# Transformer layers with cross-attention, mixture-of-experts feed-forward and causal latent attention

A Trainium2 kernel in raw Bass, and a series of changes to it. Each change is traced through the code, then its result is given.

The kernel keeps the token stream `x` in SBUF and runs several attention and expert stages on it, with one `Queue` per engine and one `Lane` per DMA stream counting marks on semaphores. A `fence` waits for every queue and lane except an optional spare lane, passes a barrier, clears the used semaphores and restarts the counts, so each loop trip counts from zero. In `latent_block`, `q` and `k` heads go through DRAM scratch and return into `heads`, two heads per trip of a 16-trip loop. Each trip takes causal row maxima on `V`, transposes them through PSUM bank 7, loads their negatives as a ninth row beside the queries, and lets a matmul against a row of ones subtract them. `A` then exponentiates the masked scores from banks 4 to 6 into `expT`, and `weigh` multiplies them with `values`, whose ninth column of ones yields the softmax denominators.

## The inputs

The reference program's inputs, by name, type and shape:

~~~text
x: float32 [2, 1024, 256]
ctx_1024: float32 [2, 77, 256]
fside_BxSxS2_0: float32 [2, 1024, 77]
mask_Bx1xSxS2_ff0: float32 [2, 1, 1024, 77]
mask_Bx1x1xS2_ff0: float32 [2, 1, 1, 77]
mask_Bx1xSxS2_ik1: int32 [2, 1, 1024, 77]
g_xattn: float32 [4]
g_ffn: float32 [4]
L0_xattn_wq: float32 [256, 16, 64]
L0_xattn_wk: float32 [256, 16, 64]
L0_xattn_wv: float32 [256, 16, 64]
L0_xattn_wo: float32 [16, 64, 256]
L0_ffn_qweights: int32 [6, 256, 256]
L0_ffn_scales: float32 [6, 256, 16]
L0_ffn_biases: float32 [6, 256]
L0_ffn_lora_a: float32 [6, 32, 256]
L0_ffn_lora_b: float32 [6, 256, 32]
L0_ffn_ln_gamma: float32 [3, 256]
L0_ffn_ln_beta: float32 [3, 256]
L1_xattn_Wq: float32 [4, 256, 16, 64]
L1_xattn_Wk: float32 [4, 256, 16, 64]
L1_xattn_Wv: float32 [4, 256, 16, 64]
L1_xattn_Wo: float32 [4, 16, 64, 256]
L1_xattn_Wth: float32 [4, 1, 32]
L1_xattn_bth: float32 [4, 32]
L1_xattn_Wto: float32 [4, 32, 1]
L1_xattn_bto: float32 [4, 1]
L1_xattn_Wf1: float32 [4, 256, 1024]
L1_xattn_bf1: float32 [4, 1024]
L1_xattn_Wf2: float32 [4, 1024, 256]
L1_xattn_bf2: float32 [4, 256]
L1_ffn_gate_w: float32 [8, 256]
L1_ffn_gate_b: float32 [8]
L1_ffn_rms_w: float32 [8]
L1_ffn_w1: float32 [8, 256, 512]
L1_ffn_b1: float32 [8, 512]
L1_ffn_w2: float32 [8, 512, 256]
L1_ffn_b2: float32 [8, 256]
L2_xattn_Wv: float32 [16, 16]
L2_xattn_Wk: float32 [16, 16]
L2_xattn_Wq: float32 [16, 16]
L2_xattn_Wo: float32 [256, 256]
L2_xattn_bo: float32 [256]
L2_ffn_gate_w: float32 [256, 8]
L2_ffn_sh_gate: float32 [256, 512]
L2_ffn_sh_up: float32 [256, 512]
L2_ffn_sh_down: float32 [512, 256]
L2_ffn_rt_gate: float32 [8, 256, 512]
L2_ffn_rt_up: float32 [8, 256, 512]
L2_ffn_rt_down: float32 [8, 512, 256]
L3_xattn_Wq: float32 [256, 256]
L3_xattn_bq: float32 [256]
L3_xattn_Wk: float32 [256, 256]
L3_xattn_bk: float32 [256]
L3_xattn_Wv: float32 [256, 256]
L3_xattn_bv: float32 [256]
L3_xattn_Wo: float32 [256, 256]
L3_xattn_bo: float32 [256]
L3_ffn_g1: float32 [256]
L3_ffn_g2: float32 [256]
L3_ffn_w_down: float32 [256, 128]
L3_ffn_wq: float32 [128, 128]
L3_ffn_wk: float32 [128, 128]
L3_ffn_wv: float32 [128, 128]
L3_ffn_w_up: float32 [128, 256]
L3_ffn_router_w: float32 [256, 8]
L3_ffn_w1: float32 [8, 256, 512]
L3_ffn_w2: float32 [8, 512, 256]
L3_ffn_w3: float32 [8, 256, 512]
~~~

## The kernel

This version passes the check below. Parts that the changes do not touch are left out, as marked.

~~~python
from contextlib import ExitStack
import numpy as np
import concourse.bass as bass
from concourse import mybir
from concourse.alu_op_type import AluOpType as ALU
F32 = mybir.dt.float32
I32 = mybir.dt.int32
ACT = mybir.ActivationFunctionType
AX = mybir.AxisListType
P = 128
B, S, D = 2, 1024, 256
KD = D // P
TB = S // P
NT = B * TB
H, S2 = 16, 77
HK = H * S2
CH = -(-HK // P)
LASTROWS = HK - (CH - 1) * P
HE = H * 64
NTE = HE // P
PAIR = 2 * S2
VPAD = P + PAIR + P
CTX = B * S2
E, F = 8, 512
FC = F // P
GRP = 512
TG = GRP // P
NG = NT // TG
NEG = -1.0e30
BANK = 512
HD3 = 8
STOP = None
class Queue:
    def __init__(self, eng, sem, step=1):
        self.eng, self.sem, self.step, self.count, self.seen = eng, sem, step, 0, {}
    def wait(self, *marks):
        for mark in marks:
            if mark is None:
                continue
            queue, value = mark
            if self.seen.get(id(queue), 0) < value:
                self.eng.wait_ge(queue.sem, value)
                self.seen[id(queue)] = value
    def mark(self, ins):
        ins.then_inc(self.sem, self.step)
        self.count += self.step
        return (self, self.count)
    def last(self):
        return (self, self.count) if self.count else None
    def __call__(self, build, *after):
        self.wait(self.last(), *after)
        return self.mark(build(self.eng))
class Lane(Queue):
    def __init__(self, sem):
        super().__init__(None, sem, 16)
def program(nc, a, out):
    with ExitStack() as ctx:
        build(nc, ctx, a, out)
def build(nc, ctx, a, out):
    def sb(name, shape, dt=F32):
        return ctx.enter_context(nc.sbuf_tensor(name, shape, dt))
    def sem(name):
        return ctx.enter_context(nc.semaphore(name))
    def scratch(name, shape):
        return nc.dram_tensor(name, shape, F32, kind="Internal").ap()
    PE = Queue(nc.tensor, sem("pe_done"))
    V = Queue(nc.vector, sem("vector_done"))
    A = Queue(nc.scalar, sem("scalar_done"))
    G = Queue(nc.gpsimd, sem("gpsimd_done"))
    SP = Queue(nc.sync, sem("sync_unused"))
    dma_lanes = dma_a, dma_b, dma_c, dma_d, dma_e, dma_f = [Lane(sem(f"dma_{n}_landed")) for n in "abcdef"]
    lanes = [PE, V, A, G, *dma_lanes]
    def load(lane, dst, src, *after, columns=False):
        SP.wait(*after)
        return lane.mark(SP.eng.dma_start(dst, src, allow_slow_non_contiguous=columns))
    ahead = dma_f
    def fence(spare=None):
        for lane in dma_lanes:
            if lane is not spare:
                SP.wait(lane.last())
        for q in (PE, V, A, G):
            q.wait(q.last())
        nc.all_engine_barrier()
        for q in lanes:
            if q.count and q is not spare:
                nc.vector.sem_clear(q.sem)
        nc.all_engine_barrier()
        for q in lanes:
            if q is not spare:
                q.count = 0
        for q in (PE, V, A, G, SP):
            q.seen = {}
    x = sb("x", [P, NT, D])
    inner = sb("inner", [P, NT, D])
    Kt = sb("Kt", [P, B, KD, HK])
    Vt = sb("Vt", [P, B, CH, D])
    weights = sb("weights", [P, 4 * 2048])
    prep = sb("prep", [P, 2048 + NTE * B * PAIR + B * NTE * VPAD])
    shared = sb("shared", [P, 2 * HK + 2 * CH * P])
    prob = shared[:, 0:2 * HK].rearrange("p (n c) -> p n c", n=2)
    probT = shared[:, 2 * HK:].rearrange("p (n c m) -> p n c m", n=2, c=CH)
    xnT = shared[:, 0:KD * NT * P].rearrange("p (k n) -> p k n", k=KD)
    bias = sb("bias", [P, NT, S2])
    ctxT = sb("ctxT", [P, KD, CTX])
    ident = sb("ident", [P, P])
    block = sb("block", [P, 8])
    ones = sb("ones", [P, P])
    small = sb("small", [P, 1024])
    bn6 = sb("bn6", [P, NT, 6])
    meanvar = sb("meanvar", [P, NT, 2])
    rstd = sb("rstd", [P, NT])
    gates = sb("gates", [P, NT, E])
    tanh_g = sb("tanh_g", [P, 8])
    xn = sb("xn", [P, 2, D])
    xnTt = sb("xnTt", [P, 2, KD, P])
    qTt = sb("qTt", [P, 2, KD, P])
    row = sb("row", [P, 2, 64])
    tmp = sb("tmp", [P, 2, D])
    psum = ctx.enter_context(nc.psum_tensor("psum", [P, 8, BANK], F32))
    flat = psum[:, :, :].rearrange("p b c -> p (b c)")
    sT = inner[:, :, :].rearrange("p t d -> p (t d)").rearrange("p (k n) -> p k n", k=KD)
    def bcast(src, n):
        return src.rearrange("(o n) -> o n", o=1).to_broadcast([P, n])
    fside = sb("fside", [P, NT, S2])
    for bt in range(B):
        load(dma_a, x[:, bt * TB:(bt + 1) * TB, :], a["x"][bt].rearrange("(t p) d -> p t d", p=P))
    graw = small[:, 0:8]
    load(dma_b, graw[:, 0:4], bcast(a["g_xattn"], 4))
    load(dma_b, graw[:, 4:8], bcast(a["g_ffn"], 4))
    ctx_rows = prep[:, 0:2 * D].rearrange("p (k d) -> p k d", k=2)
    ctx_flat = a["ctx_1024"].rearrange("b s d -> (b s) d")
    load(dma_b, ctx_rows[:, 0, :], ctx_flat[0:P])
    load(dma_b, ctx_rows[0:CTX - P, 1, :], ctx_flat[P:CTX])
    load(dma_c, fside[:, :, :], a["fside_BxSxS2_0"].rearrange("b (t p) s -> p (b t) s", p=P))
    G(lambda e: e.memset(ones[:, :], 1.0))
    G(lambda e: e.affine_select(out=ident[:, :], in_=ones[:, :], compare_op=ALU.is_equal, fill=0.0,
                                base=0, pattern=[[-1, P]], channel_multiplier=1))
    G(lambda e: e.affine_select(out=block[:, :], in_=ones[:, 0:8], compare_op=ALU.is_ge, fill=0.0,
                                base=0, pattern=[[-16, 8]], channel_multiplier=1))
    const = G(lambda e: e.affine_select(out=block[:, :], in_=block[:, :], compare_op=ALU.is_ge,
                                        fill=0.0, base=15, pattern=[[16, 8]], channel_multiplier=-1))
    A(lambda e: e.activation(tanh_g[:, :], graw, ACT.Tanh), dma_b.last())
    PE.wait(const, dma_b.last())
    for k in range(KD):
# ... lines 145 to 149 left out
    def statistics(src, inside=None, outside=None):
        for t in range(NT):
            V.wait(V.last())
            V.mark(nc.vector.bn_stats(bn6[:, t, :], src[:, t, :]))
        V.wait(V.last())
        for t in range(NT):
            V.mark(nc.vector.bn_aggr(meanvar[:, t, :], bn6[:, t, :]))
        reciprocal_root(meanvar[:, :, 1], inside, outside)
    def reciprocal_root(var, inside, outside):
        V(lambda e: e.tensor_scalar(rstd[:, :], var, inside or 0.0, None, ALU.add))
        r = A(lambda e: e.activation(rstd[:, :], rstd[:, :], ACT.Sqrt), V.last())
        V.wait(r)
        if outside:
            V(lambda e: e.tensor_scalar(rstd[:, :], rstd[:, :], outside, None, ALU.add))
        V(lambda e: e.reciprocal(rstd[:, :], rstd[:, :]))
    def normalise(dst, src, t, *after):
        return V(lambda e: e.tensor_scalar(dst, src[:, t, :], meanvar[:, t, 0:1], rstd[:, bass.ds(t, 1)],
                                           ALU.subtract, ALU.mult), *after)
    def turn(src, dst_psum, *after):
        PE.wait(*after)
        for k in range(KD):
            ins = nc.tensor.transpose(dst_psum[:, k * P:(k + 1) * P], src[:, k * P:(k + 1) * P],
                                      ident[:, :])
        return PE.mark(ins)
    class Ring:
        def __init__(self, banks):
            self.banks, self.free, self.n = banks, [None] * len(banks), -1
        def take(self):
            self.n = (self.n + 1) % len(self.banks)
            return self.banks[self.n], self.free[self.n]
        def give(self, mark):
            self.free[self.n] = mark
# ... lines 182 to 185 left out
    def clear_expanded():
        half = prep.shape[1] // 2
        G(lambda e: e.memset(prep[:, 0:half], 0.0))
        V(lambda e: e.memset(prep[:, half:], 0.0))
        fence()
    def prepare_wide(wq, wk, wv, wo, filler):
# ... lines 192 to 235 left out
        for bt in range(B):
            for c in range(0, CH, 2):
                bank, free = ring.take()
                PE.wait(lo, free)
                for i in range(2):
                    pairs = [t for t in range(NTE) if t * PAIR < (c + i + 1) * P and (t + 1) * PAIR > (c + i) * P]
                    for t in pairs:
                        at = (c + i) * P - t * PAIR + P
                        ins = nc.tensor.matmul(psum[:, bank, i * D:(i + 1) * D], vexp[:, bt, t, at:at + P], Wo[:, t, :],
                                               start=(t == pairs[0]), stop=(t == pairs[-1]))
                m = PE.mark(ins)
                ring.give(V(lambda e: e.tensor_copy(Vt[:, bt, c:c + 2, :].rearrange("p c d -> p (c d)"), psum[:, bank, :]), m))
                filler()
    def prepare_narrow(kT_of, vT_of, wo_turned, wo_after, kv_bias):
# ... lines 250 to 253 left out
        for g in range(KD):
# ... lines 255 to 261 left out
            for h in range(8):
                V(lambda e: e.tensor_scalar(Kt[:, :, g, h * S2:(h + 1) * S2],
                                            kc[:, g, :].rearrange("p (b c) -> p b c", b=B),
                                            block[:, h:h + 1], None, ALU.mult))
                at = (g * 8 + h) * S2
                V(lambda e: e.tensor_scalar(vexp16[:, :, g, at:at + S2],
                                            vc[:, g, :].rearrange("p (b c) -> p b c", b=B),
                                            block[:, h:h + 1], None, ALU.mult), zeroed)
        expanded = V.last()
        for bt in range(B):
            for c in range(CH):
# ... lines 273 to 279 left out
                m = PE.mark(ins)
                ring.give(A(lambda e: e.copy(Vt[0:rows, bt, c, :], psum[0:rows, bank, 0:D]), m))
    WIDE = [[(n * BANK, min(BANK, HK - n * BANK), [(0, n * BANK), (1, n * BANK)])] for n in range(3)]
    HALF = 8 * S2
    NARROW = [[(0, BANK, [(0, 0)])],
              [(BANK, HALF - BANK, [(0, BANK)]), (HALF, 2 * BANK - HALF, [(1, 0)])],
              [(2 * BANK, HK - 2 * BANK, [(1, 2 * BANK - HALF)])]]
    def attention(stream, pieces, scale, biased, gate, project=None, out_bias=None):
        with nc.Fori(0, B) as bt:
# ... lines 289 to 295 left out
            def normal(t):
                return normalise(xn[:, t % 2, :], stream, bt * TB + t, xn_read[t % 2])
            def turned(t, n):
                par = t % 2
                so = flat[:, (6 + par) * BANK:(6 + par) * BANK + D]
                tr = turn(xn[:, par, :], so, n, xt_read[par])
                xn_read[par] = tr
                cp = A(lambda e: e.copy(xnTt[:, par, :, :].rearrange("p k c -> p (k c)"), so), tr, lhs_read[par])
                if project is not None:
                    cp = project(par, so, cp)
                xt_read[par] = cp
                return cp
            def scores(t, cp):
                par = t % 2
                lhs = xnTt if project is None else qTt
                PE.wait(cp, free_s[par])
                for bank in pieces:
                    for at, cols, parts in bank:
                        for k, src in parts:
                            ins = nc.tensor.matmul(flat[:, par * 3 * BANK + at:par * 3 * BANK + at + cols],
                                                   lhs[:, par, k, :], Kt[:, bt, k, src:src + cols],
                                                   start=(k == parts[0][0]), stop=(k == parts[-1][0]))
                lhs_read[par] = PE.mark(ins)
                return lhs_read[par]
            def softmax(t, m):
# ... lines 321 to 331 left out
                V(lambda e: e.tensor_tensor(Pb, src, negmax.unsqueeze(2).to_broadcast([P, H, S2]), ALU.add))
                ex = A(lambda e: e.activation(prob[:, par, :], prob[:, par, :], ACT.Exp, scale=scale), V.last())
                return ex
            def share(t, ex):
                par = t % 2
                Pb = prob[:, par, :].rearrange("p (h c) -> p h c", h=H)
                total = row[:, par, H:2 * H]
                V(lambda e: e.tensor_reduce(total, Pb, AX.X, ALU.add), ex)
                V(lambda e: e.reciprocal(total, total))
                return V(lambda e: e.tensor_tensor(Pb, Pb, total.unsqueeze(2).to_broadcast([P, H, S2]), ALU.mult))
            def outputs(t, ready):
                par = t % 2
                base = par * 3 * BANK
                PE.wait(ready)
                for c in range(CH):
                    rows = min(P, HK - c * P)
                    ins = nc.tensor.transpose(flat[0:rows, base + c * P:base + (c + 1) * P],
                                              prob[:, par, c * P:c * P + rows], ident[:, :])
                m = PE.mark(ins)
                free_p[par] = m
                full = (CH - 1) * P
                A(lambda e: e.copy(probT[:, par, 0:CH - 1, :].rearrange("p c n -> p (c n)"),
                                   flat[:, base:base + full]), m, probT_read[par])
                cp = A(lambda e: e.copy(probT[0:LASTROWS, par, CH - 1, :],
                                        flat[0:LASTROWS, base + full:base + full + P]))
                free_s[par] = cp
                PE.wait(cp, free_o[par])
                o = flat[:, (6 + par) * BANK + D:(6 + par) * BANK + 2 * D]
                for c in range(CH):
                    rows = min(P, HK - c * P)
                    ins = nc.tensor.matmul(o, probT[0:rows, par, c, :], Vt[0:rows, bt, c, :],
                                           start=(c == 0), stop=(c == CH - 1 and out_bias is None))
                if out_bias is not None:
# ... lines 365 to 367 left out
            def residual(t, m):
                o = flat[:, (6 + t % 2) * BANK + D:(6 + t % 2) * BANK + 2 * D]
                tile = bt * TB + t
                free_o[t % 2] = V(lambda e: e.scalar_tensor_tensor(stream[:, tile, :], o, gate, stream[:, tile, :],
                                                                   ALU.mult, ALU.add), m)
# ... lines 373 to 376 left out
            for t in range(TB):
                ex = softmax(t, scored)
                n = normal(t + 2) if t + 2 < TB else None
                if done is not None:
                    residual(t - 1, done)
                ready = share(t, ex)
                if t + 1 < TB:
                    scored = scores(t + 1, cp)
# ... lines 385 to 389 left out
    def slot(s):
        w = weights[:, s * 3072:(s + 1) * 3072]
        return (w[:, 0:1024].rearrange("p (k f) -> p k f", k=KD), w[:, 1024:2048].rearrange("p (k f) -> p k f", k=KD),
                w[:, 2048:3072].rearrange("p (f d) -> p f d", f=FC))
# ... lines 394 to 396 left out
    def fresh_state():
        return {"ring": Ring([0, 1, 2, 3]), "hid": [None] * 4, "y": [None, None], "n": 0, "tmp": [None, None]}
# ... lines 399 to 453 left out
    def fetch_expert(lane, s, w1, w3, w2, b1, *after):
        to1, to3, to2 = slot(s)
        load(lane, to1, w1.rearrange("(k p) f -> p k f", p=P), *after)
        if w3 is not None:
            load(lane, to3, w3.rearrange("(k p) f -> p k f", p=P))
        if b1 is not None:
            load(lane, bias1[:, s, :], b1.rearrange("(f p) -> p f", p=P), columns=True)
        return load(lane, to2, w2.rearrange("(f p) d -> p f d", p=P))
    def expert_pairs(acc, fetch, func, gated, xT, gate_of):
        with nc.Fori(0, E // 2) as i:
            state = fresh_state()
            got1 = fetch(dma_b, 1, 2 * i + 1)
            experts(acc, [(0, None)], func, gated, xT, lambda s, tile: gate_of(2 * i, tile), state)
            fetch(dma_a, 0, (2 * i + 2) % E, PE.last(), A.last())
            experts(acc, [(1, got1)], func, gated, xT, lambda s, tile: gate_of(2 * i + 1, tile), state)
            fence()
# ... lines 470 to 512 left out
    def over(v):
        return v.unsqueeze(2).to_broadcast([P, NT, E])
    def first_best(best, scores_, top, order):
        V(lambda e: e.tensor_reduce(top, scores_, AX.X, ALU.max))
        V(lambda e: e.tensor_tensor(best, scores_, over(top), ALU.is_equal))
        V(lambda e: e.tensor_tensor(best, best, order.unsqueeze(1).to_broadcast([P, NT, E]), ALU.mult))
        V(lambda e: e.tensor_reduce(rank[:, :], best, AX.X, ALU.max))
        V(lambda e: e.tensor_tensor(best, best, over(rank[:, :]), ALU.is_equal))
# ... lines 521 to 524 left out
    def descending():
        for e_ in range(E):
            G(lambda e: e.memset(order[:, e_:e_ + 1], float(E - e_)))
    def finish():
        o = None
        for bt in range(B):
            o = load(dma_a, out[bt].rearrange("(t p) d -> p t d", p=P), x[:, bt * TB:(bt + 1) * TB, :])
        SP.wait(o)
    def head64(ap):
        return ap.rearrange("(k p) n h -> p k (n h)", p=P)
    def begins(stage):
        return STOP is None or (STOP[1] < stage <= STOP[0])
# ... lines 537 to 544 left out
    def quantised_ffn():
        NL, R = 6, 32
        WT = weights[:, 0:NL * 2 * D].rearrange("p (j k o) -> p j k o", j=NL, k=KD)
# ... lines 548 to 640 left out
    def decoder():
        K = 32
# ... lines 643 to 653 left out
            def vector_of(name, n):
                return a[name][layer].rearrange("(o n) -> o n", o=1).to_broadcast([P, n])
# ... lines 656 to 668 left out
            def distance_step():
                if len(steps) == K:
                    return
                j = len(steps)
                steps.append(j)
                r = prob[:, j % 2, :]
                m = A(lambda e: e.activation(r, flat_side, ACT.Relu, scale=wth[:, j:j + 1], bias=bth[:, j:j + 1]),
                      got, used[j % 2])
                used[j % 2] = V(lambda e: e.scalar_tensor_tensor(flat_bias, r, wto[:, j:j + 1], flat_bias,
                                                                 ALU.mult, ALU.add), m)
# ... lines 679 to 706 left out
        def fetch(lane, s, e, *after):
            return fetch_expert(lane, s, a["L1_ffn_w1"][e], None, a["L1_ffn_w2"][e], a["L1_ffn_b1"][e], *after)
# ... lines 709 to 747 left out
    def block_diagonal(dst, lhs, rhs, bank, landed):
        PE.wait(landed)
        m = PE.mark(nc.tensor.matmul(psum[:, bank, 0:P], lhs, rhs, start=True, stop=True))
        b3 = block[:, :].unsqueeze(2).to_broadcast([P, 8, 16])
        V(lambda e: e.tensor_tensor(dst.rearrange("p (h c) -> p h c", h=8),
                                    psum[:, bank, 0:P].rearrange("p (h c) -> p h c", h=8), b3, ALU.mult), m)
# ... lines 754 to 780 left out
        def projection(n):
            def of(dst, g):
                PE.wait(V.last())
                return PE.mark(nc.tensor.matmul(dst, bd[:, n, :], ctxT[:, g, :], start=True, stop=True))
            return of
# ... lines 786 to 791 left out
        def fetch(lane, s, e, *after):
            return fetch_expert(lane, s, a["L2_ffn_rt_gate"][e], a["L2_ffn_rt_up"][e], a["L2_ffn_rt_down"][e], None, *after)
        fetch(ahead, 0, 0)
        fetch_expert(ahead, 1, a["L2_ffn_sh_gate"], a["L2_ffn_sh_up"], a["L2_ffn_sh_down"], None)
        descending()
        load(dma_b, w_gate, a["L2_ffn_gate_w"].rearrange("(k p) e -> p k e", p=P))
        statistics(x, 1e-5)
        fence()
        feed_input(x, xnT, router(False))
        best = wide[:, 0]
        first_best(best, logits[:, :, :], top_a[:, :], order[:, :])
        V(lambda e: e.tensor_scalar(gates[:, :, :], best, tanh_g[:, 6:7], None, ALU.mult))
        A(lambda e: e.activation(top_a[:, :], top_a[:, :], ACT.Exp, scale=-1.0), V.last())
        V(lambda e: e.tensor_scalar(top_a[:, :], top_a[:, :], 1.0, None, ALU.add), A.last())
        V(lambda e: e.reciprocal(top_a[:, :], top_a[:, :]))
        V(lambda e: e.tensor_tensor(rstd[:, :], rstd[:, :], top_a[:, :], ALU.mult))
        fence()
        feed_input(x, sT)
        experts(x, [(1, None)], ACT.Silu, True, lambda s: xnT, lambda s, tile: tanh_g[:, 6:7])
        fence()
        expert_pairs(x, fetch, ACT.Silu, True, lambda s: sT, lambda e, tile: gates[:, tile, bass.ds(e, 1)])
    if begins(5):
        best_expert()
    def biased_attention():
        w = [weights[:, n * KD * D:(n + 1) * KD * D].rearrange("p (k d) -> p k d", k=KD) for n in range(4)]
        kv_bias = weights[:, 2400:2404]
        bq = weights[:, 2404:2406]
        bo = weights[0:1, 2410:2410 + D]
        for n, name in enumerate(("Wq", "Wk", "Wv", "Wo")):
            got = load(dma_a, w[n], a["L3_xattn_" + name].rearrange("(k p) d -> p k d", p=P))
        for g in range(KD):
            for n, name in enumerate(("bk", "bv")):
                load(dma_b, kv_bias[:, 2 * g + n:2 * g + n + 1],
                     a["L3_xattn_" + name][g * P:(g + 1) * P].rearrange("(p o) -> p o", o=1), columns=True)
            load(dma_b, bq[:, g:g + 1], a["L3_xattn_bq"][g * P:(g + 1) * P].rearrange("(p o) -> p o", o=1), columns=True)
        got_b = load(dma_b, bo, a["L3_xattn_bo"].rearrange("(o d) -> o d", o=1))
        statistics(x, 1e-5)
        V.wait(got_b)
        def projection(n):
            def of(dst, g):
                PE.wait(got)
                for k in range(KD):
                    ins = nc.tensor.matmul(dst, w[n][:, k, g * P:(g + 1) * P], ctxT[:, k, :], start=(k == 0), stop=(k == KD - 1))
                return PE.mark(ins)
            return of
        prepare_narrow(projection(1), projection(2), w[3], got, kv_bias)
        fence()
        q_read = [None, None]
        def project(par, so, after):
            PE.wait(after)
            for g in range(KD):
                for k in range(KD):
                    ins = nc.tensor.matmul(so[:, g * P:(g + 1) * P], w[0][:, k, g * P:(g + 1) * P], xnTt[:, par, k, :],
                                           start=(k == 0), stop=(k == KD - 1))
            m = PE.mark(ins)
            for g in range(KD):
                r = A(lambda e: e.activation(qTt[:, par, g, :], so[:, g * P:(g + 1) * P], ACT.Identity,
                                             bias=bq[:, g:g + 1]), m)
            return r
        attention(x, NARROW, 0.25, False, tanh_g[:, 3:4], project=project, out_bias=bo)
    if begins(6):
        biased_attention()
    def latent_block():
        L = H * HD3
        EPS = 1e-5
        q_dram = scratch("q_heads", (B * H, HD3, S))
        k_dram = scratch("k_heads", (B * H, HD3, S))
        heads = weights[0:HD3 + 1, 0:4 * S].rearrange("p (n s c) -> p n s c", n=2, s=2)
        values = weights[:, 4096:4096 + NT * H * 9].rearrange("p (t h c) -> p t h c", t=NT, h=H)
        small_w = weights[:, 6400:8192]
        PT_COLS = sum(S - j * P for j in range(TB))
        expT = prep[:, 0:2 * PT_COLS].rearrange("p (n c) -> p n c", n=2)
        Kflat = Kt[:, :, :, :].rearrange("p b k c -> p (b k c)")
        cosT, sinT = Kflat[:, 0:S], Kflat[:, S:2 * S]
        causal = Kflat[:, 2 * S:3 * S]
        causalT = Kflat[:, 4 * S:4 * S + P]
        mrow = Kflat[0:TB, 3 * S + 256:3 * S + 256 + 2 * P].rearrange("p (n c) -> p n c", n=2)
        Vflat = Vt[:, :, :, :].rearrange("p b c d -> p (b c d)")
        qT, kT = Vflat[:, 0:NT * P], Vflat[:, NT * P:2 * NT * P]
        cT = Vflat[:, 2 * NT * P:2 * NT * P + 2 * GRP].rearrange("p (n c) -> p n c", n=2)
        wd = prep[:, 0:KD * L].rearrange("p (k l) -> p k l", k=KD)
        wqkv = prep[:, 256:256 + 5 * L].rearrange("p (n l) -> p n l", n=5)
        w_up = small_w[:, 0:D]
        gain = small_w[:, 256:260].rearrange("p (n k) -> p n k", n=2)
        rope = prep[:, 1024:1024 + 4 * GRP].rearrange("p (n c) -> p n c", n=4)
        junk = bias[:, :, :].rearrange("p t s -> p (t s)")[:, 0:S]
        attended = shared[:, 0:NT * L].rearrange("p (t l) -> p t l", t=NT)
        maxima = row[:, :, 0:TB]
        shares = row[:, :, 16:16 + TB]
        load(dma_a, cosT, a["rope_cos"])
        load(dma_a, sinT, a["rope_sin"])
        load(dma_b, wd, a["L3_ffn_w_down"].rearrange("(k p) l -> p k l", p=P))
        for n, name in enumerate(("wq", "wk", "wv")):
            load(dma_b, wqkv[:, n, :], a["L3_ffn_" + name])
        load(dma_b, w_up, a["L3_ffn_w_up"])
        for n, name in enumerate(("g1", "g2")):
            got = load(dma_b, gain[:, n, :], a["L3_ffn_" + name].rearrange("(k p) -> p k", p=P), columns=True)
        load(dma_c, w_gate, a["L3_ffn_router_w"].rearrange("(k p) e -> p k e", p=P))
        descending()
        G(lambda e: e.memset(causal, 0.0))
        G(lambda e: e.affine_select(out=causal[:, S - P:S], in_=causal[:, S - P:S], compare_op=ALU.is_ge, fill=NEG,
                                    base=0, pattern=[[-1, P]], channel_multiplier=1))
        G(lambda e: e.memset(causalT, 0.0))
        G(lambda e: e.affine_select(out=causalT, in_=causalT, compare_op=ALU.is_ge, fill=NEG, base=0,
                                    pattern=[[1, P]], channel_multiplier=-1))
        G(lambda e: e.memset(values[:, :, :, :].rearrange("p t h c -> p (t h c)"), 1.0))
        G(lambda e: e.memset(heads[:, :, :, :].rearrange("p n s c -> p (n s c)"), 1.0))
        statistics(x, 1e-5)
        for t in range(NT):
            normalise(inner[:, t, :], x, t)
        def mean_square_statistics():
            statistics(inner, EPS)
            sq = top_a[:, :]
            V(lambda e: e.tensor_tensor(sq, meanvar[:, :, 0], meanvar[:, :, 0], ALU.mult))
            V(lambda e: e.tensor_tensor(meanvar[:, :, 1], meanvar[:, :, 1], sq, ALU.add))
            reciprocal_root(meanvar[:, :, 1], EPS, None)
            V(lambda e: e.memset(meanvar[:, :, 0], 0.0))
        mean_square_statistics()
        for n in range(2):
            w = wqkv[:, n, :].rearrange("p (j two) -> p j two", two=2)
            sw = wqkv[:, 3 + n, :].rearrange("p (j two) -> p j two", two=2)
            V(lambda e: e.tensor_scalar(sw[:, :, 0], w[:, :, 1], -1.0, None, ALU.mult), got)
            V(lambda e: e.tensor_scalar(sw[:, :, 1], w[:, :, 0], 1.0, None, ALU.mult))
        fence()
        feed_input(inner, xnT, gain=gain[:, 0, :])
        cT_read = None
        for g in range(NG):
            par = g % 2
            for k in range(KD):
                ins = nc.tensor.matmul(psum[:, 0, :], wd[:, k, :], xnT[:, k, g * GRP:(g + 1) * GRP],
                                       start=(k == 0), stop=(k == KD - 1))
            cp = A(lambda e: e.copy(cT[:, par, :], psum[:, 0, :]), PE.mark(ins))
            PE.wait(cp, cT_read)
            for n, w in enumerate((0, 3, 1, 4)):
                m = PE.mark(nc.tensor.matmul(psum[:, 1 + n, :], wqkv[:, w, :], cT[:, par, :], start=True, stop=True))
            for t in range(TG):
                mv = PE.mark(nc.tensor.matmul(psum[:, 5, t * P:(t + 1) * P], cT[:, par, t * P:(t + 1) * P],
                                              wqkv[:, 2, :], start=True, stop=True))
            at = (g * GRP) % S
            for n, dst in ((0, qT), (2, kT)):
                V(lambda e: e.tensor_tensor(rope[:, n, :], psum[:, 1 + n, :], cosT[:, at:at + GRP], ALU.mult), m)
                V(lambda e: e.tensor_tensor(rope[:, n + 1, :], psum[:, 2 + n, :], sinT[:, at:at + GRP], ALU.mult))
                V(lambda e: e.tensor_tensor(dst[:, g * GRP:(g + 1) * GRP], rope[:, n, :], rope[:, n + 1, :], ALU.add))
            cT_read = A(lambda e: e.copy(values[:, g * TG:(g + 1) * TG, :, 0:HD3],
                                         psum[:, 5, :].rearrange("p (t h c) -> p t h c", t=TG, h=H)), mv)
            PE.wait(V.last(), cT_read)
        for n, (src, dst) in enumerate(((qT, q_dram), (kT, k_dram))):
            for bt in range(B):
                load(dma_a, dst[bt * H:(bt + 1) * H].rearrange("h c s -> (h c) s"), src[:, bt * S:(bt + 1) * S], V.last())
        fence()
        def fetch_head(lane, slot_, index, *after):
            load(lane, heads[0:HD3, 0, slot_, :], q_dram[index], *after)
            return load(lane, heads[0:HD3, 1, slot_, :], k_dram[index])
        for s in range(2):
            fetch_head(dma_a, s, s)
        fence()
        start = [sum(S - i * P for i in range(j)) for j in range(TB)]
        with nc.Fori(0, B * H // 2) as i:
            free = [None, None]
            n = 0
            def score_maxima(s):
                nonlocal n
                for t in range(TB):
                    cols = (t + 1) * P
                    base = (n % 2) * 2 * BANK
                    PE.wait(free[n % 2])
                    for at in range(0, cols, BANK):
                        w = min(BANK, cols - at)
                        ins = nc.tensor.matmul(flat[:, base + at:base + at + w], heads[0:HD3, 0, s, t * P:(t + 1) * P],
                                               heads[0:HD3, 1, s, at:at + w], start=True, stop=True)
                    m = PE.mark(ins)
                    free[n % 2] = V(lambda e: e.tensor_tensor_reduce(
                        junk[:, 0:cols], flat[:, base:base + cols], causal[:, S - cols:S], 1.0, -3.0e38,
                        ALU.add, ALU.max, maxima[:, s, t:t + 1]), m)
                    n += 1
                return V.last()
            def maxima_row(s, m):
                PE.wait(m, A.last())
                tr = PE.mark(nc.tensor.transpose(psum[0:TB, 7, s * P:(s + 1) * P], maxima[:, s, :], ident[:, :]))
                cp = A(lambda e: e.mul(mrow[:, s, :], psum[0:TB, 7, s * P:(s + 1) * P], -1.0), tr)
                return load((dma_c, dma_d)[s], heads[HD3:HD3 + 1, 0, s, :], mrow[:, s, :], cp)
            ring = Ring([4, 5, 6])
            def exponentials(s, landed):
                for j in range(TB):
                    for at in range(j * P, S, BANK):
                        w = min(BANK, S - at)
                        bank, fr = ring.take()
                        PE.wait(landed, fr)
                        m = PE.mark(nc.tensor.matmul(psum[:, bank, 0:w], heads[:, 1, s, j * P:(j + 1) * P],
                                                     heads[:, 0, s, at:at + w], start=True, stop=True))
                        to = start[j] + at - j * P
                        if at == j * P:
                            m = V(lambda e: e.tensor_tensor(psum[:, bank, 0:P], psum[:, bank, 0:P], causalT, ALU.add), m)
                        ex = A(lambda e: e.activation(expT[:, s, to:to + w], psum[:, bank, 0:w], ACT.Exp,
                                                      scale=float(HD3) ** -0.5), m)
                        ring.give(ex)
                return PE.last()
            def weigh(s):
                PE.wait(A.last(), free[0], free[1])
                o = psum[:, 2 * s, 0:TB * 9].rearrange("p (t c) -> p t c", c=9)
                for t in range(TB):
                    for j in range(t + 1):
                        at = start[j] + (t - j) * P
                        ins = nc.tensor.matmul(o[:, t, :], expT[:, s, at:at + P],
                                               values[:, (i // 8) * TB + j, (2 * i + s) % H, :],
                                               start=(j == 0), stop=(j == t))
                m = PE.mark(ins)
                V(lambda e: e.reciprocal(shares[:, s, :], o[:, :, HD3]), m)
                dst = attended.rearrange("p (b t) (h c) -> p b t h c", b=B, h=H)[:, i // 8, :, (2 * i + s) % H, :]
                V(lambda e: e.tensor_tensor(dst, o[:, :, 0:HD3], shares[:, s, :].unsqueeze(2).to_broadcast([P, TB, HD3]),
                                            ALU.mult))
            m0 = score_maxima(0)
            m1 = score_maxima(1)
            r0 = maxima_row(0, m0)
            r1 = maxima_row(1, m1)
            for s, r in ((0, r0), (1, r1)):
                read = exponentials(s, r)
                fetch_head((dma_a, dma_b)[s], s, (2 * i + 2 + s) % (B * H), read)
            weigh(0)
            weigh(1)
            fence()
        oT_read, free = [None, None], [None, None]
        for t in range(NT):
            par = t % 2
            bank = psum[:, par, :]
            PE.wait(free[par])
            tr = PE.mark(nc.tensor.transpose(bank[:, 0:P], attended[:, t, :], ident[:, :]))
            cp = A(lambda e: e.copy(xnTt[:, par, 0, :], bank[:, 0:P]), tr, oT_read[par])
            PE.wait(cp)
            m = PE.mark(nc.tensor.matmul(bank[:, D:2 * D], xnTt[:, par, 0, :], w_up, start=True, stop=True))
            oT_read[par] = m
            free[par] = V(lambda e: e.tensor_tensor(inner[:, t, :], bank[:, D:2 * D], inner[:, t, :], ALU.add), m)
        mean_square_statistics()
        gain2 = small[:, 600:602]
        V(lambda e: e.tensor_copy(gain2, gain[:, 1, :]))
        fence()
        def fetch(lane, s, e, *after):
            return fetch_expert(lane, s, a["L3_ffn_w1"][e], a["L3_ffn_w3"][e], a["L3_ffn_w2"][e], None, *after)
        fetch(ahead, 0, 0)
        feed_input(inner, xnT, router(False, gain2), gain=gain2)
        p, first_, second_, left = (wide[:, n] for n in range(4))
        V(lambda e: e.tensor_reduce(top_a[:, :], logits[:, :, :], AX.X, ALU.max))
        V(lambda e: e.tensor_tensor(p, logits[:, :, :], over(top_a[:, :]), ALU.subtract))
        A(lambda e: e.activation(p, p, ACT.Exp), V.last())
        V.wait(A.last())
        first_best(first_, p, top_a[:, :], order[:, :])
        V(lambda e: e.scalar_tensor_tensor(left, first_, -2.0, p, ALU.mult, ALU.add))
        first_best(second_, left, top_b[:, :], order[:, :])
        V(lambda e: e.tensor_tensor(first_, first_, second_, ALU.add))
        V(lambda e: e.tensor_tensor(top_a[:, :], top_a[:, :], top_b[:, :], ALU.add))
        V(lambda e: e.reciprocal(top_a[:, :], top_a[:, :]))
        V(lambda e: e.tensor_tensor(p, p, over(top_a[:, :]), ALU.mult))
        V(lambda e: e.tensor_tensor(p, p, first_, ALU.mult))
        V(lambda e: e.tensor_scalar(gates[:, :, :], p, tanh_g[:, 7:8], None, ALU.mult))
        for t in range(NT):
            V(lambda e: e.scalar_tensor_tensor(x[:, t, :], inner[:, t, :], tanh_g[:, 7:8], x[:, t, :], ALU.mult, ALU.add))
        fence()
        expert_pairs(x, fetch, ACT.Silu, True, lambda s: xnT, lambda e, tile: gates[:, tile, bass.ds(e, 1)])
    if begins(7):
        latent_block()
    finish()
_TYPES = {"f": F32, "i": I32}
def rotation_tables():
    freq = np.float32(1.0) / np.float32(10000.0) ** (np.arange(0, HD3, 2, dtype=np.float32) / np.float32(HD3))
    angle = freq[:, None] * np.arange(S, dtype=np.float32)[None, :]
    rows = np.tile(np.repeat(angle, 2, axis=0), (H, 1))
    return np.cos(rows).astype(np.float32), np.sin(rows).astype(np.float32)
def kernel(**inputs):
    import concourse.bacc as bacc
    from concourse.bass_utils import run_bass_kernel_spmd
    nc = bacc.Bacc("TRN2", target_bir_lowering=False, num_devices=1)
    arrays, aps = {}, {}
    for name, value in inputs.items():
        v = np.ascontiguousarray(value)
        arrays["in_" + name] = v
        aps[name] = nc.dram_tensor("in_" + name, v.shape, _TYPES[v.dtype.kind], kind="ExternalInput").ap()
    for name, table in zip(("rope_cos", "rope_sin"), rotation_tables()):
        arrays["in_" + name] = table
        aps[name] = nc.dram_tensor("in_" + name, table.shape, F32, kind="ExternalInput").ap()
    out = nc.dram_tensor("out_0", (B, S, D), F32, kind="ExternalOutput").ap()
# ... lines 1072 to 1075 left out
~~~

## The check

Each version is built for the chip and then run in the instruction-level simulator with its race detector on. The run must end, and the outputs must be finite and agree with the reference within bounds. A version can fail by a data race (a PSUM bank conflict among them), a semaphore race, a deadlock, NaN or inf, wrong values, a read of memory that it has not written, or a refusal by the build. The simulator fills memory that was never written with NaN and refuses most reads of bytes that still belong to an earlier tile.

## Change 1, to the kernel above

~~~diff
--- before.py
+++ after.py
@@ -985,9 +985,13 @@
                         ex = A(lambda e: e.activation(expT[:, s, to:to + w], psum[:, bank, 0:w], ACT.Exp,
                                                       scale=float(HD3) ** -0.5), m)
                         ring.give(ex)
+                        if at == j * P:
+                            d = expT[:, s, to:to + P]
+                            G(lambda e: e.affine_select(out=d, in_=d, compare_op=ALU.is_ge, fill=0.0, base=0,
+                                                        pattern=[[1, P]], channel_multiplier=-1), ex)
                 return PE.last()
             def weigh(s):
-                PE.wait(A.last(), free[0], free[1])
+                PE.wait(A.last(), G.last(), free[0], free[1])
                 o = psum[:, 2 * s, 0:TB * 9].rearrange("p (t c) -> p t c", c=9)
                 for t in range(TB):
                     for j in range(t + 1):
~~~

The change has `G` run an in-place `affine_select` on each diagonal P-column block of `expT` after its `Exp`, and makes `weigh` also wait on `G.last()`. Two things are to be checked: whether the select's pattern keeps exactly the entries whose query column is not below the key partition, and whether `G.last()` in `weigh` covers every select on the `expT` blocks its matmuls read.

The stationary operand is `heads[:, 1, s, j * P:(j + 1) * P]`, so partition p of `expT` is key `j * P + p`. At `at == j * P`, column c of `d` is query `j * P + c`. With `base=0`, `pattern=[[1, P]]` and `channel_multiplier=-1` the tested value is c - p, and `ALU.is_ge` keeps c >= p and fills 0.0 elsewhere. This is the triangle that `causalT` already carries, so the select overwrites only exponentials that `NEG` has driven to 0.

Each select waits for its own `ex`, and every later `Exp` of the trip writes columns outside `d`. Each call on `G` also waits for `self.last()` and adds 1. A head has eight diagonal blocks, and `weigh(0)` is called after `exponentials` has run for both heads, so `G.last()` stands at 16 there.

The count begins at 0 in every trip, because `fence()` clears `G`'s used semaphore. Its barrier also keeps the next trip's `Exp` behind these selects. Both calls of `weigh` read finished blocks.

Verdict: it passes the check.

Result: the version passed the check.

## Change 2, to the kernel above

~~~diff
--- before.py
+++ after.py
@@ -5,6 +5,7 @@
 from concourse.alu_op_type import AluOpType as ALU
 F32 = mybir.dt.float32
 I32 = mybir.dt.int32
+BF16 = mybir.dt.bfloat16
 ACT = mybir.ActivationFunctionType
 AX = mybir.AxisListType
 P = 128
@@ -61,14 +62,15 @@
         return ctx.enter_context(nc.sbuf_tensor(name, shape, dt))
     def sem(name):
         return ctx.enter_context(nc.semaphore(name))
-    def scratch(name, shape):
-        return nc.dram_tensor(name, shape, F32, kind="Internal").ap()
+    def scratch(name, shape, dt=F32):
+        return nc.dram_tensor(name, shape, dt, kind="Internal").ap()
     PE = Queue(nc.tensor, sem("pe_done"))
     V = Queue(nc.vector, sem("vector_done"))
     A = Queue(nc.scalar, sem("scalar_done"))
     G = Queue(nc.gpsimd, sem("gpsimd_done"))
     SP = Queue(nc.sync, sem("sync_unused"))
-    dma_lanes = dma_a, dma_b, dma_c, dma_d, dma_e, dma_f = [Lane(sem(f"dma_{n}_landed")) for n in "abcdef"]
+    dma_lanes = [Lane(sem(f"dma_{n}_landed")) for n in "abcdefghij"]
+    dma_a, dma_b, dma_c, dma_d, dma_e, dma_f, *more_lanes = dma_lanes
     lanes = [PE, V, A, G, *dma_lanes]
     def load(lane, dst, src, *after, columns=False):
         SP.wait(*after)
@@ -895,7 +897,7 @@
         G(lambda e: e.affine_select(out=causalT, in_=causalT, compare_op=ALU.is_ge, fill=NEG, base=0,
                                     pattern=[[1, P]], channel_multiplier=-1))
         G(lambda e: e.memset(values[:, :, :, :].rearrange("p t h c -> p (t h c)"), 1.0))
-        G(lambda e: e.memset(heads[:, :, :, :].rearrange("p n s c -> p (n s c)"), 1.0))
+        G(lambda e: e.memset(heads[:, 1, :, :].rearrange("p s c -> p (s c)"), 1.0))
         statistics(x, 1e-5)
         for t in range(NT):
             normalise(inner[:, t, :], x, t)
~~~

The change adds a `BF16` name, a `dt` parameter to `scratch` and four more DMA lanes, and narrows the ones memset of `heads` to `heads[:, 1]`. Two things are to be checked: whether DMAs write all nine partitions of `heads[:, 0]` before `exponentials` reads them, and whether `fence` waits on and clears the semaphores of the enlarged `dma_lanes` list correctly, unused lanes included.

`heads` spans partitions 0 to 8. `fetch_head` writes `heads[0:HD3, 0, slot_, :]`, partitions 0 to 7, for both slots before the loop, and a `fence()` waits for `dma_a`. Refills inside the loop wait for `read`, and the trip's closing `fence()` waits for them. Partition 8 comes from `mrow[:, s, :]`, 8 x 128 = 1024 elements, on `dma_c` or `dma_d`. That mark is `landed`, and `PE.wait(landed, fr)` stands before each matmul of `exponentials(s)`. Of half 0, `score_maxima` reads only `heads[0:HD3, 0, ...]`. So the memset of half 0 fed no read, while row `HD3` of half 1, which no load writes, keeps its ones.

`dma_lanes` holds ten lanes; the first six are bound to the old names and `lanes` unpacks the same objects. The diff hands `more_lanes` to no `load`, so their `count` stays 0. For them `lane.last()` is `None`, which `wait` skips, and `if q.count` skips `sem_clear`. Used lanes, except one passed as `spare`, are waited for in full, cleared between two barriers, and their counts set back to 0. `scratch` called with two arguments still builds `F32`, and `BF16` is not used.

Verdict: it passes the check.

Result: the version passed the check.

## Change 3, on top of change 1

~~~diff
--- before.py
+++ after.py
@@ -864,7 +864,6 @@
         Kflat = Kt[:, :, :, :].rearrange("p b k c -> p (b k c)")
         cosT, sinT = Kflat[:, 0:S], Kflat[:, S:2 * S]
         causal = Kflat[:, 2 * S:3 * S]
-        causalT = Kflat[:, 4 * S:4 * S + P]
         mrow = Kflat[0:TB, 3 * S + 256:3 * S + 256 + 2 * P].rearrange("p (n c) -> p n c", n=2)
         Vflat = Vt[:, :, :, :].rearrange("p b c d -> p (b c d)")
         qT, kT = Vflat[:, 0:NT * P], Vflat[:, NT * P:2 * NT * P]
@@ -891,9 +890,6 @@
         G(lambda e: e.memset(causal, 0.0))
         G(lambda e: e.affine_select(out=causal[:, S - P:S], in_=causal[:, S - P:S], compare_op=ALU.is_ge, fill=NEG,
                                     base=0, pattern=[[-1, P]], channel_multiplier=1))
-        G(lambda e: e.memset(causalT, 0.0))
-        G(lambda e: e.affine_select(out=causalT, in_=causalT, compare_op=ALU.is_ge, fill=NEG, base=0,
-                                    pattern=[[1, P]], channel_multiplier=-1))
         G(lambda e: e.memset(values[:, :, :, :].rearrange("p t h c -> p (t h c)"), 1.0))
         G(lambda e: e.memset(heads[:, :, :, :].rearrange("p n s c -> p (n s c)"), 1.0))
         statistics(x, 1e-5)
@@ -966,7 +962,7 @@
                     n += 1
                 return V.last()
             def maxima_row(s, m):
-                PE.wait(m, A.last())
+                PE.wait(m)
                 tr = PE.mark(nc.tensor.transpose(psum[0:TB, 7, s * P:(s + 1) * P], maxima[:, s, :], ident[:, :]))
                 cp = A(lambda e: e.mul(mrow[:, s, :], psum[0:TB, 7, s * P:(s + 1) * P], -1.0), tr)
                 return load((dma_c, dma_d)[s], heads[HD3:HD3 + 1, 0, s, :], mrow[:, s, :], cp)
@@ -980,8 +976,6 @@
                         m = PE.mark(nc.tensor.matmul(psum[:, bank, 0:w], heads[:, 1, s, j * P:(j + 1) * P],
                                                      heads[:, 0, s, at:at + w], start=True, stop=True))
                         to = start[j] + at - j * P
-                        if at == j * P:
-                            m = V(lambda e: e.tensor_tensor(psum[:, bank, 0:P], psum[:, bank, 0:P], causalT, ALU.add), m)
                         ex = A(lambda e: e.activation(expT[:, s, to:to + w], psum[:, bank, 0:w], ACT.Exp,
                                                       scale=float(HD3) ** -0.5), m)
                         ring.give(ex)
~~~

The change removes `causalT` and its `V` addition before `Exp`, leaving masking to the `affine_select`, and drops `A.last()` from the wait in `maxima_row`. Two things are to be checked: whether the second transpose into PSUM bank 7 is still ordered after `A`'s read of that bank for the first, and whether unmasked exponentials above the diagonal, however large, never reach `weigh`.

`score_maxima` marks `V` eight times per head, so `m0` is 8 and `m1` is 16, with 16 marks on PE. `maxima_row(0, m0)` issues PE's mark 17, a transpose into `psum[0:TB, 7, 0:P]`, and `A`'s `mul` waits for 17 and reads it. `maxima_row(1, m1)` then transposes into `psum[0:TB, 7, P:2 * P]` behind `PE.wait(m)` alone, `V` at 16. In the trip so far PE has waited for `V` alone, and `V` for PE and itself, never for `A`, so nothing orders this write after that read. Both touch bank 7, partitions 0 to 7. The Trainium skill's PSUM page says two engines on one bank and 32-partition quadrant at the same time collide even at disjoint columns, reads included. This is a data race.

The select puts 0.0 above the diagonal and `weigh` waits for `G.last()`, so those exponentials do not reach its matmuls. They can be large: `maxima` cover causal keys only, so without `causalT` the argument of `Exp` can be above 0, but the fill replaces a large finite result. `exponentials` issues its matmuls after both transposes, so the bank 7 race is met before any of them.

Verdict: it fails with a data race.

Result: the version failed with a data race.

~~~text
PsumBankConflict: PSUM bank conflict (core 0): PE WRITE(psum) and the earlier Activation READ(psum) both use PSUM bank 7, partitions 0-31, and nothing orders them: the earlier instruction is Activation instruction #1749 and engine PE is only synchronized with Activation instructions through #1748. Two engines may not access one 2048-byte PSUM bank within the same 32-partition quadrant at the same time, reads included and whether or not their bytes overlap (here partitions 0-7 on Activation and 0-7 on PE): the bank is one single-ported RAM per partition and the hardware does not arbitrate. On trn2 the NEFF runs to completion and NRT reports TRAINIUM_NC_ERROR_TYPE_PSUM_COLLISION (NRT_EXEC_COMPLETED_WITH_ERR, code 1004), a colliding read can return corrupted data and a colliding Activation or DVE write is mostly dropped; measured for every pairing of a PE write, an Activation read or write and a DVE read or write in one block, clean across quadrants and across banks. Order the two with a semaphore wait, or put them on different banks. (neuron-cc's scheduler fences such pairs, in a pass concourse does not run; Tile serializes the accesses to each PSUM bank.)
[cut]
~~~

## Change 4, to the kernel above

~~~diff
--- before.py
+++ after.py
@@ -895,7 +895,7 @@
         G(lambda e: e.affine_select(out=causalT, in_=causalT, compare_op=ALU.is_ge, fill=NEG, base=0,
                                     pattern=[[1, P]], channel_multiplier=-1))
         G(lambda e: e.memset(values[:, :, :, :].rearrange("p t h c -> p (t h c)"), 1.0))
-        G(lambda e: e.memset(heads[:, :, :, :].rearrange("p n s c -> p (n s c)"), 1.0))
+        G(lambda e: e.memset(heads[:, 1, :, :].rearrange("p s c -> p (s c)"), 1.0))
         statistics(x, 1e-5)
         for t in range(NT):
             normalise(inner[:, t, :], x, t)
~~~

The change narrows the memset of `heads` to 1.0 so that it covers only `heads[:, 1]`, the key half, and no longer `heads[:, 0]`. Two things are to be checked: whether `fetch_head` and the `mrow` load together write every element of `heads[:, 0]` that a matmul reads, before that read, and whether row `HD3` of `heads[:, 1]` still holds ones throughout the loop.

The matmul in `exponentials` reads `heads[:, 0, s, at:at + w]`, nine partitions. Partitions 0 to 7 are written by `fetch_head`: before the loop for slots 0 and 1, followed by a `fence()` that waits for `dma_a`, and in each of the 16 trips on `dma_a` and `dma_b`, which the closing `fence()` waits for. Partition 8 is written by the load of `mrow[:, s, :]`, 8 x 128 values filling all 1024 columns of `heads[HD3:HD3 + 1, 0, s, :]`. Its mark is passed as `landed`, and `PE.wait(landed, fr)` precedes the matmuls. The only earlier reader, `score_maxima`, stops at partition `HD3 - 1`. No read depends on the dropped half of the memset.

`heads[:, 1]` is columns 2048 to 4095 of `weights`, partitions 0 to 8, so the narrowed memset still sets row `HD3` to 1.0. Fences stand between it and the first `fetch_head`, which writes `heads[0:HD3, 1, slot_, :]`, partitions 0 to 7. The `mrow` load goes to half 0, and `values` begins at column 4096. Row `HD3` keeps its ones through every trip, and the product still adds the negated maximum.

Verdict: it passes the check.

Result: the version passed the check.
